# A change to a kernel

A Trainium2 kernel in raw Bass for eight cores. Each change is traced through the code before it is run; then its result is given, and at the end why.

## The inputs

From the reference program:

~~~python
kernel_name = 'mk_seq_preln_d1_jaxref_1024_10f608'
def setup_inputs(seed: int = 0):
    np.random.seed(seed)
    _w = jnp.asarray
    def _L0_attn_setup():
        import jax, jax.numpy as jnp
        import numpy as np
        DIM = 1024
        HEADS = 16
        DHEAD = 64
        INNER = HEADS * DHEAD
        B, N = (1, 2048)
        ROPE_BASE = 10000.0
        LN_EPS = 1e-05
        def rope_tables(seq_len, d, dtype):
            theta = 1.0 / ROPE_BASE ** (jnp.arange(0, d, 2, dtype=dtype) / d)
            pos = jnp.arange(seq_len, dtype=dtype)
            freqs = pos[:, None] * theta[None, :]
            emb = jnp.concatenate([freqs, freqs], axis=-1)
            return (jnp.cos(emb), jnp.sin(emb))
        def apply_rotary(x, cos, sin):
            x1, x2 = (x[..., ::2], x[..., 1::2])
            x_rot = jnp.stack([-x2, x1], axis=-1).reshape(x.shape)
            return x * cos + x_rot * sin
        key = jax.random.key(seed)
        ks = jax.random.split(key, 6)
        x = jax.random.normal(ks[0], (B, N, DIM), dtype=jnp.float32)
        gamma = jnp.ones((DIM,), dtype=jnp.float32)
        Wq = jax.random.normal(ks[1], (DIM, INNER), dtype=jnp.float32) * 0.02
        Wkv = jax.random.normal(ks[2], (DIM, 2 * INNER), dtype=jnp.float32) * 0.02
        W_bilinear = jnp.eye(DHEAD, dtype=jnp.float32)[None] + jax.random.normal(ks[3], (HEADS, DHEAD, DHEAD), dtype=jnp.float32) * 0.02
        Wo = jax.random.normal(ks[4], (INNER, DIM), dtype=jnp.float32) * 0.02
        return {'x': x, 'gamma': gamma, 'Wq': Wq, 'Wkv': Wkv, 'W_bilinear': W_bilinear, 'Wo': Wo}
    _L0_attn_in = _L0_attn_setup()
    def _L0_ffn_setup():
        import jax, jax.numpy as jnp
        import numpy as np
        B, S, D, H, E, K = (4, 1024, 1024, 2048, 8, 2)
        key = jax.random.key(seed)
        ks = jax.random.split(key, 5)
        s = 0.02
        return {'x': jax.random.normal(ks[0], (B, S, D), jnp.float32), 'W1': jax.random.normal(ks[1], (E, H, D), jnp.float32) * s, 'b1': jnp.zeros((E, H), jnp.float32), 'W2': jax.random.normal(ks[2], (E, D, H), jnp.float32) * s, 'b2': jnp.zeros((E, D), jnp.float32), 'Wg': jax.random.normal(ks[3], (E, D), jnp.float32) * s, 'bg': jnp.zeros((E,), jnp.float32)}
    _L0_ffn_in = _L0_ffn_setup()
    _d = {
        "L0_attn_x": _L0_attn_in["x"],
        "L0_attn_gamma": _L0_attn_in["gamma"],
        "L0_attn_Wq": _L0_attn_in["Wq"],
        "L0_attn_Wkv": _L0_attn_in["Wkv"],
        "L0_attn_W_bilinear": _L0_attn_in["W_bilinear"],
        "L0_attn_Wo": _L0_attn_in["Wo"],
        "L0_ffn_W1": _L0_ffn_in["W1"],
        "L0_ffn_b1": _L0_ffn_in["b1"],
        "L0_ffn_W2": _L0_ffn_in["W2"],
        "L0_ffn_b2": _L0_ffn_in["b2"],
        "L0_ffn_Wg": _L0_ffn_in["Wg"],
        "L0_ffn_bg": _L0_ffn_in["bg"],
    }
    _x0 = _d["L0_attn_x"]
    _d["L0_attn_x"] = jax.random.normal(jax.random.fold_in(jax.random.key(seed), 1), (4, 4096, 1024), dtype=_x0.dtype)
    del _x0
    return _d
~~~

## The kernel

This version passes the check below. Parts that the changes do not touch are left out, as marked.

~~~python
import itertools
import numpy as np
import ml_dtypes
from contextlib import ExitStack
import concourse.bass as bass
import concourse.mybir as mybir
from concourse.bass_utils import run_bass_kernel_spmd
F32 = mybir.dt.float32
BF16 = mybir.dt.bfloat16
U32 = mybir.dt.uint32
AF = mybir.ActivationFunctionType
ALU = mybir.AluOpType
AX = mybir.AxisListType
SEQ = 4096
OWN = 2048
D = 1024
H = 16
DH = 64
NPAIR = 8
HID = 2048
NEXP = 8
EPS = 1e-5
# ... lines 23 to 29 stand in the diff
VT = 384
NR = 6
KB = 1024
GUESS = 1593424000.0
SBUF_BYTES = 207 * 1024
class Arena:
    def __init__(self, nc, st):
        self.words = SBUF_BYTES // 4
        self.t = st.enter_context(nc.sbuf_tensor("arena", [128, self.words], F32))
        self.off = 0
        self.marks = []
    def _alloc(self, bytes_pp):
        off = (self.off + 63) // 64 * 64
        assert off + bytes_pp <= SBUF_BYTES, f"arena overflow: {off}+{bytes_pp}"
        self.off = off + bytes_pp
        return off
    def f32(self, cols, rows=128):
        off = self._alloc(cols * 4)
        return self.t[0:rows, off // 4: off // 4 + cols]
    def bf16(self, cols, rows=128):
        off = self._alloc(cols * 2 + (cols * 2) % 4)
        nw = (cols * 2 + 3) // 4
        return self.t[0:rows, off // 4: off // 4 + nw].bitcast(BF16)[:, 0:cols]
    def u32(self, cols):
        return self.f32(cols).bitcast(U32)
    def mark(self):
        self.marks.append(self.off)
    def reset(self):
        self.off = self.marks.pop()
class Sems:
    def __init__(self, nc, st):
        self.nc, self.st, self.of = nc, st, {}
    def __getitem__(self, name):
        if name not in self.of:
            self.of[name] = self.st.enter_context(self.nc.semaphore("s_" + name))
        return self.of[name]
def build_nc():
    nc = bass.Bass("TRN2", target_bir_lowering=False)
    dt = nc.dram_tensor
    x_roll = dt("x_roll", [SEQ, D], F32, kind="ExternalInput").ap()
    gamma = dt("gamma", [128, 8], F32, kind="ExternalInput").ap()
    wq = dt("wq", [D, D], F32, kind="ExternalInput").ap()
    wkv = dt("wkv", [D, 2 * D], F32, kind="ExternalInput").ap()
    wbt2 = dt("wbt2", [128, H * DH], F32, kind="ExternalInput").ap()
    wo = dt("wo", [128, 8 * D], F32, kind="ExternalInput").ap()
    w1t = dt("w1t", [NEXP, 128, 8 * HID], F32, kind="ExternalInput").ap()
    w2t = dt("w2t", [NEXP, 128, 16 * D], F32, kind="ExternalInput").ap()
    b1c = dt("b1c", [128, NEXP * (HID // 128)], F32, kind="ExternalInput").ap()
    b2 = dt("b2", [NEXP, D], F32, kind="ExternalInput").ap()
    wgt = dt("wgt", [128, 8 * NEXP], F32, kind="ExternalInput").ap()
    bg = dt("bg", [1, NEXP], F32, kind="ExternalInput").ap()
    costab = dt("costab", [128, SEQ], BF16, kind="ExternalInput").ap()
    sintab = dt("sintab", [128, SEQ], BF16, kind="ExternalInput").ap()
    identb = dt("identb", [128, 128], BF16, kind="ExternalInput").ap()
    ones128b = dt("ones128b", [128, 128], BF16, kind="ExternalInput").ap()
    onesrow_f = dt("onesrow_f", [1, 128], F32, kind="ExternalInput").ap()
    identf = dt("identf", [128, 128], F32, kind="ExternalInput").ap()
    iotas = dt("iotas", [128, 40], F32, kind="ExternalInput").ap()
    toks = dt("toks", [128, 16], U32, kind="ExternalInput").ap()
    blank = dt("blank", [CAP, XW // 2], F32, kind="ExternalInput").ap()
    trib = dt("trib", [128, 128], BF16, kind="ExternalInput").ap()
    xbuf = dt("xbuf", [NEXP * OWN, XW // 2], F32).ap()
    aod = dt("aod", [7, 128, OWN], BF16).ap()
    w1h = dt("w1h", [NEXP, 128, 8 * HID], BF16).ap()
    w2h = dt("w2h", [NEXP, 128, 16 * D], BF16).ap()
    out = dt("out", [OWN + CAP, D], F32, kind="ExternalOutput").ap()
    with ExitStack() as st:
        S = Sems(nc, st)
        A = Arena(nc, st)
        PB = st.enter_context(nc.psum_tensor("PB", [128, 4096], F32))
        pb = [PB[:, i * 512:(i + 1) * 512] for i in range(8)]
        pbT = PB[:, 3584:4096].bitcast(BF16)
        pbV = [PB[:, 0:512].bitcast(BF16), PB[:, 512:1024].bitcast(BF16)]
        c_ident = A.bf16(128)
        c_ones128b = A.bf16(128)
        c_onesrow = A.f32(128, rows=1)
# ... lines 106 to 118 left out
        s_bv = A.f32(16, rows=1)
# ... lines 120 to 141 left out
        a_qT = [None, A.bf16(OWN)]
# ... lines 143 to 146 left out
        a_qT[0] = A.bf16(OWN)
# ... lines 148 to 177 left out
        a_aoT = A.bf16(8 * OWN)
        xr_w = A.f32(16 * XW // 2)
        f_xr = xr_w.bitcast(BF16).rearrange("p (m f) -> p m f", f=XW)
        f_tail = xr_w.rearrange("p (m f) -> p m f", f=XW // 2)[:, :, D // 2:D // 2 + 4]
# ... lines 182 to 185 left out
        f_w2 = [A.bf16(16 * D), None]
        A.off = base + 135 * KB
        f_w1[1] = A.bf16(8 * HID)
        f_w2[1] = A.bf16(16 * D)
# ... lines 190 to 301 left out
        FILLED = [off for off in range(6, 128) if off % 32 not in (1, 2, 3)]
# ... lines 303 to 312 left out
        def pieces_due(q, off):
            if off not in FILLED:
                return 0
            n, span, at = piece_count(q), len(FILLED), FILLED.index(off)
            return (at + 1) * n // span - at * n // span
        def group_of(q):
            return (q + 1) // 2
        def piece_pe(e, q, kind, i, piece, last):
# ... lines 321 to 323 left out
            bank = pb[6 + u % 2]
# ... lines 325 to 386 left out
        def unit_dve(e, q, kind, i):
            toks = slice(i * 512, (i + 1) * 512)
# ... lines 389 to 394 left out
            bank = pb[6 + u % 2]
# ... lines 396 to 424 left out
            elif kind == "n":
                if q:
                    e.wait_ge(S["fu"], unit_no[q - 1, "t", 0] + 1)
                e.tensor_reduce(s_nm[:, i:i + 1], bank, axis=AX.X, op=ALU.max).then_inc(S["fe"], 1)
# ... lines 429 to 436 left out
        def turn_dve(e, q, kind, i, toks):
# ... lines 438 to 444 left out
            if kind == "r":
                if q >= 2 and i == 0:
                    e.wait_ge(S["sim"], 128 * (q - 1))
                e.tensor_tensor(out=a_kT[q % 2][:, toks], in0=a_t1[n % 3], in1=a_sw[n % 3],
                                op=ALU.add).then_inc(S["kt"], 1)
# ... lines 450 to 456 left out
            else:
# ... lines 458 to 460 left out
                e.tensor_tensor(out=a_qr[i % 2], in0=a_t1[n % 3], in1=a_sw[n % 3],
                                op=ALU.add).then_inc(S["qr"], 1)
# ... lines 463 to 490 left out
        def end_piece_pe(e, kind, i, piece, bank):
            m, oh = i // 2, i % 2
            if kind == "o":
# ... lines 494 to 498 left out
                return e.matmul(bank, a_aoT[:, piece * OWN + m * 128:piece * OWN + (m + 1) * 128],
                                r_wo[:, piece * D + oh * 512:piece * D + (oh + 1) * 512],
                                start=(piece == 0), stop=(piece == 6))
            if kind == "l":
                e.wait_ge(S["quo"], 29 + m // 4)
                return e.matmul(bank, a_aoT[:, 7 * OWN + m * 128:7 * OWN + (m + 1) * 128],
                                r_wo[:, 7 * D + oh * 512:7 * D + (oh + 1) * 512],
                                start=True, stop=True)
            if kind == "x":
                if piece == 0:
                    e.wait_ge(S["lap"], i + 1)
                for d in (2 * piece, 2 * piece + 1):
                    r = e.transpose(bank.bitcast(BF16)[:, d * 128:(d + 1) * 128],
                                    f_xr[:, i, d * 128:(d + 1) * 128], c_ident)
# ... lines 513 to 539 left out
        def end_unit_dve(e, kind, i):
# ... lines 541 to 551 left out
            bank = pb[6 + u % 2]
            if kind == "o":
                m, oh = i // 2, i % 2
                half = r_x[m % NR][:, oh * 512:(oh + 1) * 512]
                if oh == 0:
                    e.wait_ge(S[f"rx{m % NR}"], 16 * (m // NR + 1))
                e.wait_ge(S["fu"], u + 1)
                e.tensor_tensor(out=half, in0=half, in1=bank, op=ALU.add).then_inc(S["fe"], 1)
            elif kind == "l":
                m, oh = i // 2, i % 2
                half = r_x[m % NR][:, oh * 512:(oh + 1) * 512]
                emptied(e, 8, "o", i)
                e.wait_ge(S["fu"], u + 1)
                e.tensor_tensor(out=half, in0=half, in1=bank, op=ALU.add).then_inc(S["fe"], 1)
# ... lines 566 to 568 left out
                e.bn_stats(f_st[m % 2][:, oh * 6:oh * 6 + 6], half).then_inc(S["lst"], 1)
                if oh:
# ... lines 571 to 575 left out
            elif kind == "g":
                sl = slice(i * 8, (i + 1) * 8)
                e.wait_ge(S["fu"], u + 1)
                e.tensor_tensor(out=f_lg[:, sl], in0=bank[:, 0:8], in1=c_bg,
                                op=ALU.add).then_inc(S["fe"], 1)
# ... lines 581 to 586 left out
            else:
# ... lines 588 to 590 left out
                if i == 3:
                    e.tensor_reduce(f_cnt[:, 0:1], bank[:, 32:40], axis=AX.X,
# ... lines 593 to 595 left out
                e.tensor_tensor(out=f_p2, in0=bank[:, 0:32], in1=c_iota[:, 8:40],
                                op=ALU.add).then_inc(S["fe"], 1)
# ... lines 598 to 603 left out
        def root_end_dve(e, c, k):
            v, half, z, s1, s2 = f_rt[0], f_rt[1], f_rt[2:6], f_rt[6], f_rt[7]
            done = 12 * c
            if k == 0:
# ... lines 608 to 610 left out
                e.tensor_scalar(out=v, in0=f_mv[c % 2][:, 1:8:2], scalar1=EPS, scalar2=None,
                                op0=ALU.add).then_inc(S["lrt"], 1)
                e.wait_ge(S["lrt"], done + 1)
                e.tensor_scalar(out=half.bitcast(U32), in0=v.bitcast(U32), scalar1=1,
                                scalar2=None, op0=ALU.logical_shift_right).then_inc(S["lrt"], 1)
                e.wait_ge(S["lrt"], done + 2)
                e.tensor_scalar(out=z[0].bitcast(U32), in0=half.bitcast(U32), scalar1=-1.0,
                                scalar2=GUESS, op0=ALU.mult, op1=ALU.add).then_inc(S["lrt"], 1)
# ... lines 619 to 627 left out
            e.scalar_tensor_tensor(out=z[k], in0=s2, scalar=3.0 * factor * factor, in1=z[k - 1],
                                   op0=ALU.add, op1=ALU.mult).then_inc(S["lrt"], 1)
# ... lines 630 to 636 left out
        def choose_dve(e, g):
            m0, c0 = 4 * g, 32 * g
            csl = slice(c0, c0 + 32)
# ... lines 640 to 651 left out
            e.tensor_tensor(out=f_ms[:, csl], in0=f_m1[:, csl], in1=f_m2[:, csl],
                            op=ALU.add).then_inc(S["gms"], 1)
        def weigh_dve(e, g):
            m0 = 4 * g
            w1c, w2c = slice(m0, m0 + 4), slice(16 + m0, 20 + m0)
            e.wait_ge(S["gex"], g + 1)
            e.tensor_scalar(out=f_ex[:, m0:m0 + 4], in0=f_dl[:, m0:m0 + 4], scalar1=1.0,
                            scalar2=None, op0=ALU.add).then_inc(S["gw"], 1)
# ... lines 660 to 669 left out
        def place_dve(e, g):
            m0, csl = 4 * g, slice(32 * g, 32 * g + 32)
            emptied(e, 8, "p", g)
            for k, mk in enumerate((f_m1, f_m2)):
# ... lines 674 to 677 left out
                e.tensor_reduce(f_df[:, 4 * k:4 * k + 4], by_tile(f_pr), axis=AX.X,
                                op=ALU.add).then_inc(S["gdf"], 1)
# ... lines 680 to 682 left out
        def turned_act(e, m):
# ... lines 684 to 687 left out
            e.activation(out=f_tT[m % 2], in_=pb[6 + u % 2].bitcast(BF16),
# ... lines 689 to 693 left out
        def shift_dve(e, q, u, bank):
            def v(k):
                return s_bv[0:1, k:k + 1]
            e.tensor_reduce(s_bv[0:1, 0:2], bank[0:1, 0:256].rearrange("p (k t) -> p k t", k=2),
                            axis=AX.X, op=ALU.max).then_inc(S["fe"], 1)
# ... lines 699 to 704 left out
            e.tensor_scalar(out=v(4).bitcast(U32), in0=v(3).bitcast(U32), scalar1=532487669.0,
                            scalar2=None, op0=ALU.add).then_inc(S["bch"], 1)
            for k in range(2):
# ... lines 708 to 711 left out
                e.scalar_tensor_tensor(out=v(6 + 3 * k), in0=v(5 + 3 * k), scalar=v(2), in1=y,
                                       op0=ALU.mult, op1=ALU.add).then_inc(S["bch"], 1)
                e.wait_ge(S["bch"], done + 2)
                e.tensor_scalar(out=v(7 + 3 * k), in0=v(6 + 3 * k),
                                scalar1=0.5 if k == 0 else -0.5,
                                scalar2=0.0 if k == 0 else SHIFT, op0=ALU.mult,
                                op1=ALU.add).then_inc(S["bch"], 1)
# ... lines 719 to 758 left out
        def lift_pe(e, t):
# ... lines 760 to 762 left out
            for d in range(8):
                r = e.transpose(
                    PB[:, (t % 4) * 512:(t % 4 + 1) * 512].bitcast(BF16)[:, d * 128:(d + 1) * 128],
                    n_xn[t % 4][:, d * 128:(d + 1) * 128], c_ident)
            r.then_inc(S["nlt"], 1)
        def first_values_pe(e, tile):
            j, half = tile // 2, tile % 2
# ... lines 770 to 772 left out
            if half == 0 and j >= 2:
                e.wait_ge(S["v0e"], j - 1)
            for d in range(8):
                r = e.matmul(pb[4 + j % 2][:, half * 256:(half + 1) * 256],
                             a_xnT[:, d, tile * 128:(tile + 1) * 128],
                             a_wv[:, d * 256:(d + 1) * 256], start=(d == 0), stop=(d == 7))
            if half:
                r.then_inc(S["v0"], 1)
        def first_values_act(e, j):
# ... lines 782 to 784 left out
            e.activation(out=values_of(0, j), in_=pb[4 + j % 2].rearrange(
                "p (b k f) -> p b k f", k=2, f=64), func=AF.Copy).then_inc(S["v0e"], 1)
        def begin_pe(e):
            e.wait_ge(S["c_ident"], 16)
# ... lines 789 to 848 left out
        def const_act(e):
            e.dma_start(out=c_ident, in_=identb[:]).then_inc(S["c_ident"], 16)
# ... lines 851 to 862 left out
        def cast_pool(e, p, first, last):
            for k in range(16 * NEXP):
                s = 7 * k + 3
                if p * 128 + first <= s < p * 128 + last:
                    ex, src, dst = (k // 16, w1t, w1h) if k % 16 < 8 else (k // 16, w2t, w2h)
                    cols = slice(k % 8 * 2048, (k % 8 + 1) * 2048)
                    e.wait_ge(S["av"], s)
                    e.dma_start(out=dst[ex][:, cols], in_=src[ex][:, cols]).then_inc(
# ... lines 871 to 897 left out
        def scores_pe(e, n):
# ... lines 899 to 904 left out
            for hp in range(2):
                r = e.matmul(pb[(n % 2) * 2 + hp],
# ... lines 907 to 910 left out
        def values_pe(e, n):
# ... lines 912 to 917 left out
            for hp in range(2):
# ... lines 919 to 921 left out
                r = e.matmul(pb[4 + hp], a_v[p // 2 % 2][:, v0:v0 + 128],
# ... lines 923 to 970 left out
        def attn_act(e):
# ... lines 972 to 990 left out
            e.activation(out=a_rec[64:128, :], in_=pb[5][0:64, :], func=AF.Copy).then_inc(
                S["aex"], 1)
            e.activation(out=a_av[0:64, :], in_=pb[4][0:64, :], func=AF.Copy).then_inc(
                S["aex"], 1)
            e.activation(out=a_av[64:128, :], in_=pb[5][64:128, :], func=AF.Copy).then_inc(
                S["aex"], 1)
            e.wait_ge(S["cast"], 16 * 16 * NEXP)
            e.dma_start(out=f_w2[0], in_=w2h[0]).then_inc(S["wa2"], 16)
# ... lines 999 to 1005 left out
        def divide_dve(e, c, k):
            p, qc = c // 4, c % 4
            if k == 0:
# ... lines 1009 to 1011 left out
                if c == 31:
                    e.tensor_copy(a_rec[0:64, :], pb[4][64:128, :]).then_inc(S["aev"], 2)
                    return
                e.tensor_copy(a_rec[0:64, :], pb[4][64:128, :])
                e.tensor_copy(a_av[0:64, :], pb[4][0:64, :]).then_inc(S["aev"], 1)
                e.tensor_copy(a_rec[64:128, :], pb[5][0:64, :])
                e.tensor_copy(a_av[64:128, :], pb[5][64:128, :]).then_inc(S["aev"], 1)
                return
            part = slice((k - 1) * 128, k * 128)
# ... lines 1021 to 1023 left out
            e.reciprocal(a_rec[:, part], a_rec[:, part]).then_inc(S["rec"], 1)
            if k < 4:
                return
            if c >= 27:
                dst = a_aoT[:, p * OWN + qc * 512:p * OWN + (qc + 1) * 512]
# ... lines 1029 to 1062 left out
        def attn_sp(e):
            for p in range(7):
                steps, left = filling(p)
                for off in range(128):
# ... lines 1067 to 1072 left out
                    for kind, i, piece, last in steps[off]:
                        if last and kind in "kq":
                            swap_dma(e, p + 1, kind, i)
                        if last and p == 6 and kind == "k" and i == 7:
                            e.wait_ge(S["ao0"], 16 * 12)
                            e.wait_ge(S["ao1"], 16 * 12)
                            for k in range(6):
                                e.dma_start(out=a_aoT[:, k * OWN:(k + 1) * OWN],
# ... lines 1081 to 1083 left out
            e.dma_start(out=a_aoT[:, 6 * OWN:6 * OWN + 3 * 512],
# ... lines 1085 to 1106 left out
        def end_pool(e):
# ... lines 1108 to 1111 left out
            for g in range(4):
# ... lines 1113 to 1115 left out
                for m in range(4 * g, 4 * g + 4):
                    for k in range(2):
                        e.indirect_dma_start(
                            out=xbuf[:], out_offset=bass.IndirectOffsetOnAxis(
                                ap=f_du[k][:, m:m + 1], axis=0),
                            in_=xr_w[:, m * XW // 2:(m + 1) * XW // 2],
                            in_offset=None).then_inc(S["sc"], 16)
        with nc.Block("attn") as blk:
            def sp(e):
                begin_sp(e)
                attn_sp(e)
            def pool(e):
                e.dma_start(out=c_wbt, in_=wbt2[:]).then_inc(S["wbt"], 16)
                weights_pool(e, 0)
                e.dma_start(out=c_wg, in_=wgt[:]).then_inc(S["cwg"], 16)
                begin_pool(e)
                for q in range(1, NPAIR):
                    weights_pool(e, q)
                    e.wait_ge(S["fu"], unit_no[q - 1, "n", 1] + 1)
                    for ex in ((q,) if q < 7 else (7, 0)):
                        e.dma_start(out=xbuf[ex * OWN:ex * OWN + CAP, :],
                                    in_=blank[:]).then_inc(S["fill"], 16)
                    if q >= 2:
                        cast_pool(e, q - 2, 108, 128)
                cast_pool(e, 6, 0, 128)
                end_pool(e)
            def act(e):
                begin_act(e)
                attn_act(e)
            def pe(e):
                begin_pe(e)
                attn_pe(e)
            def dve(e):
                begin_dve(e)
                attn_dve(e)
            blk.sync(sp)
            blk.gpsimd(pool)
            blk.scalar(act)
            blk.tensor(pe)
            blk.vector(dve)
        A.off = base
        f_xT = A.bf16(8 * CAP)
        f_hT = A.bf16(16 * CAP)
        f_y = [A.f32(D) for _ in range(NY)]
        f_b2 = [[None, None], [None, A.f32(512)]]
        assert A.off <= base + 49 * KB
        A.off = base + 81 * KB
        f_rows = A.f32(NJ * XW // 2)
        f_rowb = f_rows.bitcast(BF16).rearrange("p (j f) -> p j f", f=XW)
        f_rowt = f_rows.rearrange("p (j f) -> p j f", f=XW // 2)[:, :, D // 2:D // 2 + 4]
        f_b2[0] = [A.f32(512) for _ in range(2)]
        f_b2[1][0] = A.f32(512)
        f_tok = [A.u32(NJ) for _ in range(2)]
        f_wsel = [A.f32(NJ) for _ in range(2)]
        f_wtmp = A.f32(NJ)
        assert A.off <= base + 99 * KB
        A.off = base
        g_res = [A.f32(D) for _ in range(12)]
        A.off = base + 81 * KB
        g_res += [A.f32(D) for _ in range(4)]
        g_comb = A.f32(128)
        g_comb2 = A.f32(128)
        A.off = base + 135 * KB
        g_lnT = A.bf16(8 * OWN)
        g_hT = A.bf16(16 * 512)
# ... lines 1181 to 1195 stand in the diff
                    e.dma_start(out=f_b2[ex % 2][oh],
                                in_=b2[ex:ex + 1, oh * 512:(oh + 1) * 512].broadcast_to(
# ... lines 1198 to 1204 stand in the diff
                    e.wait_ge(S["yb"], k + 1)
                    if j == 0:
                        for b in range(NY):
# ... lines 1208 to 1243 stand in the diff
            e.dma_start(out=f_w2[1], in_=w2h[1]).then_inc(S["wb2"], 16)
            for ex in range(NEXP):
                for g in range(2):
                    for hf in range(16):
                        n = (ex * 2 + g) * 16 + hf
                        e.wait_ge(S["hmm"], n + 1)
                        if g == 0 and hf == 0 and ex:
                            e.wait_ge(S["ymm"], 2 * NJ * ex)
# ... lines 1252 to 1270 stand in the diff
                e.wait_ge(S["xev"], NJ * (ex + 1))
                for g in range(2):
                    for hf in range(16):
                        n = (ex * 2 + g) * 16 + hf
                        if n >= 4:
# ... lines 1276 to 1289 stand in the diff
                            e.wait_ge(S["ya"], k - 3)
# ... lines 1291 to 1311 stand in the diff
                e.tensor_copy(f_tok[ex % 2], f_rowt[:, :, 0].bitcast(U32)).then_inc(S["tok"], 1)
                e.scalar_tensor_tensor(out=f_wtmp, in0=f_rowt[:, :, 1], scalar=float(ex),
                                       in1=f_rowt[:, :, 2], op0=ALU.is_equal,
                                       op1=ALU.mult).then_inc(S["wt"], 1)
                e.wait_ge(S["wt"], ex + 1)
                e.tensor_tensor(out=f_wsel[ex % 2], in0=f_wtmp, in1=f_rowt[:, :, 3],
                                op=ALU.add).then_inc(S["wsel"], 1)
                e.wait_ge(S[f"b2{ex % 2}"], 32 * (ex // 2 + 1))
                for j in range(NJ):
# ... lines 1321 to 1336 stand in the diff
            e.wait_ge(S["fu"], UNITS)
            for m in range(16):
                e.dma_start(out=g_res[m], in_=out[m * 128:(m + 1) * 128, :]).then_inc(
                    S["drs"], 16)
            e.wait_ge(S["gtr"], 16)
            for ex in range(NEXP):
                if ex >= 2:
                    e.wait_ge(S["dyev"], 32 * (ex - 1))
                e.dma_start(out=g_b2[ex % 2],
                            in_=b2[ex:ex + 1, :].broadcast_to((128, D))).then_inc(
                                S[f"db2{ex % 2}"], 16)
            for m in range(16):
                e.wait_ge(S["dyev"], 7 * 32 + 2 * (m + 1))
                e.dma_start(out=out[m * 128:(m + 1) * 128, :], in_=g_res[m]).then_inc(
                    S["dout"], 16)
            e.wait_ge(S["dout"], 16 * 16)
        def dense_pool(e):
            e.wait_ge(S["sc"], 16 * 32)
            for ex in range(1, NEXP):
                e.wait_ge(S["dh"], ex * 64)
                e.dma_start(out=f_w1[0], in_=w1t[ex]).then_inc(S["dw1"], 16)
                e.wait_ge(S["dyev"], ex * 32)
                e.dma_start(out=f_w2[0], in_=w2t[ex]).then_inc(S["dw2"], 16)
        def dense_act(e):
            for ex in range(NEXP):
                for tc in range(4):
                    for hf in range(16):
                        n = (ex * 4 + tc) * 16 + hf
                        e.wait_ge(S["dhmm"], n + 1)
                        if hf == 0 and n:
                            e.wait_ge(S["dymm"], (ex * 4 + tc) * 8)
                        e.activation(out=g_hT[:, hf * 512:(hf + 1) * 512], in_=pb[hf % 4],
                                     func=AF.Relu,
                                     bias=c_b1[:, ex * 16 + hf:ex * 16 + hf + 1]).then_inc(
                                         S["dh"], 1)
        def dense_pe(e):
            emptied(e, 8, "p", 3)
            e.wait_ge(S["sc"], 16 * 32)
            for m in range(16):
                if m:
                    e.wait_ge(S["dlev"], m)
                for d in range(8):
                    r = e.transpose(pbT[:, d * 128:(d + 1) * 128],
                                    f_xr[:, m, d * 128:(d + 1) * 128], c_ident)
                r.then_inc(S["gtr"], 1)
            for ex in range(NEXP):
                if ex:
                    e.wait_ge(S["dw1"], 16 * ex)
                else:
                    e.wait_ge(S["wa1"], 16)
                for tc in range(4):
                    for hf in range(16):
                        n = (ex * 4 + tc) * 16 + hf
                        if n >= 4:
                            e.wait_ge(S["dh"], n - 3)
                        elif n == 0:
                            e.wait_ge(S["dlev"], 16)
                        for d in range(8):
                            r = e.matmul(
                                pb[hf % 4],
                                f_w1[0][:, d * HID + hf * 128:d * HID + (hf + 1) * 128],
                                g_lnT[:, d * OWN + tc * 512:d * OWN + (tc + 1) * 512],
# ... lines 1399 to 1405 left out
                    for m4 in range(4):
                        m = tc * 4 + m4
                        for oh in range(2):
                            k = (ex * 4 + tc) * 8 + m4 * 2 + oh
                            b = 4 + (m4 * 2 + oh) % 4
                            if k >= 4:
                                e.wait_ge(S["dyb"], k - 3)
                            for hf in range(16):
                                r = e.matmul(
                                    pb[b],
                                    g_hT[:, hf * 512 + m4 * 128:hf * 512 + (m4 + 1) * 128],
                                    f_w2[0][:, hf * D + oh * 512:hf * D + (oh + 1) * 512],
                                    start=(hf == 0), stop=(hf == 15))
                            r.then_inc(S["dymm"], 1)
        def dense_dve(e):
            w1b = f_w[:, 0:16].unsqueeze(2).broadcast_to((128, 16, 8))
            w2b = f_w[:, 16:32].unsqueeze(2).broadcast_to((128, 16, 8))
            e.wait_ge(S["gw"], 16)
            e.tensor_tensor(out=by_tile(g_comb), in0=by_tile(f_m1), in1=w1b, op=ALU.mult)
            e.tensor_tensor(out=by_tile(g_comb2), in0=by_tile(f_m2), in1=w2b,
                            op=ALU.mult).then_inc(S["dc"], 1)
            e.wait_ge(S["dc"], 1)
            e.tensor_tensor(out=g_comb, in0=g_comb, in1=g_comb2, op=ALU.add).then_inc(S["dc"], 1)
            e.wait_ge(S["dc"], 2)
            for m in range(16):
                e.wait_ge(S["gtr"], m + 1)
                e.tensor_copy(
                    g_lnT.rearrange("p (d c) -> p d c", d=8)[:, :, m * 128:(m + 1) * 128],
                    pbT.rearrange("p (d c) -> p d c", d=8)).then_inc(S["dlev"], 1)
            for ex in range(NEXP):
                for m in range(16):
                    for oh in range(2):
                        k = ex * 32 + m * 2 + oh
                        e.wait_ge(S["dymm"], k + 1)
                        if k == 0:
                            e.wait_ge(S["drs"], 16 * 16)
                        if k % 32 == 0:
                            e.wait_ge(S[f"db2{ex % 2}"], 16 * (ex // 2 + 1))
                        if oh == 0 and k:
                            e.wait_ge(S["dyev"], k)
                        e.tensor_tensor(out=g_t[:, oh * 512:(oh + 1) * 512],
                                        in0=g_b2[ex % 2][:, oh * 512:(oh + 1) * 512],
                                        in1=pb[4 + (m * 2 + oh) % 4],
                                        op=ALU.add).then_inc(S["dyb"], 1)
                        e.wait_ge(S["dyb"], k + 1)
                        e.scalar_tensor_tensor(
                            out=g_res[m][:, oh * 512:(oh + 1) * 512],
                            in0=g_t[:, oh * 512:(oh + 1) * 512],
                            scalar=g_comb[:, m * 8 + ex:m * 8 + ex + 1],
                            in1=g_res[m][:, oh * 512:(oh + 1) * 512],
                            op0=ALU.mult, op1=ALU.add).then_inc(S["dyev"], 1)
        with nc.Block("ffn") as blk:
            def most_tokens(e):
                e.wait_ge(S["flag"], 1)
                return e.value_load(f_flag[0:1, 0:1])
            def sp(e):
                n = most_tokens(e)
# ... lines 1463 to 1493 stand in the diff
            blk.tensor(pe)
            blk.vector(dve)
    return nc
def _host_constants():
    i = np.arange(0, DH, 2, dtype=np.float64) / DH
    theta = 1.0 / (10000.0 ** i)
    pos = np.arange(SEQ, dtype=np.float64)
    ang = pos[None, :] * theta[(np.arange(128) % 32)][:, None]
    cosfm = np.cos(ang).astype(np.float32)
    sinfm = np.sin(ang).astype(np.float32)
    identb = np.eye(128, dtype=np.float32)
    sinfm[0::2] *= -1.0
    bf = lambda a: np.ascontiguousarray(a.astype(ml_dtypes.bfloat16))
    return dict(costab=bf(cosfm), sintab=bf(sinfm), identb=bf(identb),
                ones128b=bf(np.ones((128, 128), np.float32)),
                onesrow_f=np.ones((1, 128), np.float32),
                identf=identb.copy(),
                iotas=np.tile(np.concatenate([np.arange(8), np.tile(np.arange(8) * OWN, 4)])[
                    None, :].astype(np.float32), (128, 1)),
                toks=np.ascontiguousarray((np.arange(16)[None, :] * 128 + np.arange(128)[
                    :, None]).astype(np.uint32)),
                blank=_blank_rows(),
                trib=bf(np.triu(np.ones((128, 128), np.float32), 1)))
def _blank_rows():
    a = np.zeros((CAP, XW // 2), np.float32)
    a[:, D // 2 + 1] = -1.0
    a.view(np.uint32)[:, D // 2] = OWN + np.arange(CAP)
    return a
def make_in_maps(L0_attn_x, L0_attn_gamma, L0_attn_Wq, L0_attn_Wkv, L0_attn_W_bilinear,
                 L0_attn_Wo, L0_ffn_W1, L0_ffn_b1, L0_ffn_W2, L0_ffn_b2, L0_ffn_Wg,
                 L0_ffn_bg):
    C = np.ascontiguousarray
    x = np.asarray(L0_attn_x, dtype=np.float32)
    consts = _host_constants()
    A = np.asarray(L0_attn_W_bilinear, np.float32).transpose(0, 2, 1)
    wb_half = C(A.transpose(1, 0, 2).reshape(64, H * DH))
    wbt2 = np.concatenate([wb_half, wb_half], axis=0)
    shared = dict(
        gamma=C(np.asarray(L0_attn_gamma, np.float32).reshape(8, 128).T),
        wq=C(np.asarray(L0_attn_Wq, np.float32)),
        wkv=C(np.asarray(L0_attn_Wkv, np.float32)),
        wbt2=C(wbt2),
        wo=C(np.asarray(L0_attn_Wo, np.float32).reshape(8, 128, D)
             .transpose(1, 0, 2).reshape(128, 8 * D)),
        w1t=C(np.asarray(L0_ffn_W1, np.float32).transpose(0, 2, 1)
              .reshape(NEXP, 8, 128, HID).transpose(0, 2, 1, 3)
              .reshape(NEXP, 128, 8 * HID)),
        w2t=C(np.asarray(L0_ffn_W2, np.float32).transpose(0, 2, 1)
              .reshape(NEXP, 16, 128, D).transpose(0, 2, 1, 3)
              .reshape(NEXP, 128, 16 * D)),
        b1c=C(np.asarray(L0_ffn_b1, np.float32).reshape(NEXP, HID // 128, 128)
              .transpose(2, 0, 1).reshape(128, NEXP * (HID // 128))),
        b2=C(np.asarray(L0_ffn_b2, np.float32)),
        wgt=C(np.asarray(L0_ffn_Wg, np.float32).T.reshape(8, 128, NEXP)
              .transpose(1, 0, 2).reshape(128, 8 * NEXP)),
        bg=C(np.asarray(L0_ffn_bg, np.float32)[None, :]),
# ... lines 1550 to 1552 left out
    for core in range(8):
        s, o = core // 2, core % 2
        xo = x[s, o * OWN:(o + 1) * OWN]
        xr = x[s, (1 - o) * OWN:(2 - o) * OWN]
        m = dict(shared)
        m["x_roll"] = C(np.concatenate([xo, xr], axis=0))
        own_sl = slice(o * OWN, (o + 1) * OWN)
        oth_sl = slice((1 - o) * OWN, (2 - o) * OWN)
        m["costab"] = C(np.concatenate([consts["costab"][:, own_sl],
                                        consts["costab"][:, oth_sl]], axis=1))
        m["sintab"] = C(np.concatenate([consts["sintab"][:, own_sl],
                                        consts["sintab"][:, oth_sl]], axis=1))
# ... lines 1565 to 1567 left out
def kernel(**inputs):
# ... lines 1569 to 1574 left out
    for core in range(8):
        s, o = core // 2, core % 2
        outp[s, o * OWN:(o + 1) * OWN] = res.results[core]["out"][0:OWN]
    return outp
~~~

## The check

Each version is built for the chip and then run in the instruction-level simulator with its race detector on. The run must end, and the outputs must be finite and agree with the reference within bounds. A version can fail by a data race, a semaphore race, a deadlock, NaN or inf, wrong values, a read of memory that it has not written, or a refusal by the build. The simulator fills memory that was never written with NaN and refuses most reads of bytes that still belong to an earlier tile. The race detector takes semaphore waits and drains, with what follows from them, as order. Queue order serves between TensorE's matmuls and transposes, except in the row-tile case below; on another engine it does not order a compute instruction's write after an earlier compute instruction's read, whatever the distance. It also counts as data races, when nothing orders them, two engines on one PSUM bank and 32-partition quadrant, reads included; two matmuls from different row tiles of one tiling mode into one bank and quadrant; and two Pool instructions in which different Q7 cores both read or both write the same 16 partitions, the cores being counted from each operand's start partition. A wait on an engine's compute instruction covers its earlier compute instructions. Most reads of SBUF or PSUM bytes last written under another tensor's name are refused, padding included.

## Change 1, to the kernel above

~~~diff
--- before.py
+++ after.py
@@ -23,7 +23,6 @@
 SHIFT = 40.0
 CAP = 640
 NJ = CAP // 128
-HC = CAP // 2
 NY = 4
 XW = D + 8
 NP = 7
@@ -1181,15 +1180,18 @@
         g_b2 = [A.f32(D) for _ in range(2)]
         g_t = A.f32(D)
         assert A.off <= SBUF_BYTES, A.off
-        def slots_sp(e):
+        def slots_sp(e, cap):
+            part = cap - 512
             e.wait_ge(S["sc"], 16 * 32)
             for ex in range(NEXP):
                 if ex:
                     e.wait_ge(S["xtr"], NJ * ex)
                     e.wait_ge(S["wsel"], ex)
-                e.dma_start(out=f_rows.rearrange("p (j f) -> p j f", f=XW // 2),
-                            in_=xbuf[ex * OWN:ex * OWN + CAP, :].rearrange(
+                e.dma_start(out=f_rows.rearrange("p (j f) -> p j f", f=XW // 2)[:, 0:4, :],
+                            in_=xbuf[ex * OWN:ex * OWN + 512, :].rearrange(
                                 "(j p) f -> p j f", p=128)).then_inc(S["rows"], 16)
+                e.dma_start(out=f_rows.rearrange("p (j f) -> p j f", f=XW // 2)[0:part, 4, :],
+                            in_=xbuf[ex * OWN + 512:ex * OWN + cap, :]).then_inc(S["rows"], 16)
                 if ex >= 2:
                     e.wait_ge(S["ya"], 2 * NJ * (ex - 1))
                 for oh in range(2):
@@ -1198,7 +1200,7 @@
                                     (128, 512))).then_inc(S[f"b2{ex % 2}"], 16)
         def uses(b, n):
             return (n + NY - 1 - b) // NY
-        def slots_pool(e):
+        def slots_pool(e, cap):
             for ex in range(NEXP):
                 for j in range(NJ):
                     k = ex * NJ + j
@@ -1208,36 +1210,41 @@
                             e.wait_ge(S[f"ysc{b}"], 16 * uses(b, k))
                         if ex == 0:
                             stored(e)
+                    rows = 128 if j < 4 else cap - 512
                     e.indirect_dma_start(
                         out=out[:], out_offset=bass.IndirectOffsetOnAxis(
-                            ap=f_tok[ex % 2][:, j:j + 1], axis=0),
-                        in_=f_y[k % NY], in_offset=None,
+                            ap=f_tok[ex % 2][0:rows, j:j + 1], axis=0),
+                        in_=f_y[k % NY][0:rows, :], in_offset=None,
                         compute_op=ALU.add).then_inc(S[f"ysc{k % NY}"], 16)
             for b in range(NY):
                 e.wait_ge(S[f"ysc{b}"], 16 * uses(b, NEXP * NJ))
-        def turn_slots_pe(e, ex, j):
+        def turn_slots_pe(e, ex, j, cap):
             k = ex * NJ + j
+            rows = 128 if j < 4 else cap - 512
             if j == 0:
-                e.wait_ge(S["rows"], 16 * (ex + 1))
+                e.wait_ge(S["rows"], 32 * (ex + 1))
             if k >= 2:
                 e.wait_ge(S["xev"], k - 1)
             for d in range(8):
-                r = e.transpose(pbV[k % 2][:, d * 128:(d + 1) * 128],
-                                f_rowb[:, j, d * 128:(d + 1) * 128], c_ident)
+                r = e.transpose(pbV[k % 2][:, d * rows:(d + 1) * rows],
+                                f_rowb[0:rows, j, d * 128:(d + 1) * 128],
+                                c_ident[0:rows, 0:rows])
             r.then_inc(S["xtr"], 1)
-        def turn_slots_act(e, ex, j):
+        def turn_slots_act(e, ex, j, cap):
             k = ex * NJ + j
+            rows = 128 if j < 4 else cap - 512
             e.wait_ge(S["xtr"], k + 1)
             if j == 0 and ex:
                 e.wait_ge(S["hmm"], 32 * ex)
-            e.activation(out=f_xT.rearrange("p (d c) -> p d c", d=8)[
-                :, :, j * 128:(j + 1) * 128],
-                in_=pbV[k % 2].rearrange("p (d c) -> p d c", d=8),
+            e.activation(out=f_xT[:, 0:8 * cap].rearrange("p (d c) -> p d c", d=8)[
+                :, :, j * 128:j * 128 + rows],
+                in_=pbV[k % 2][:, 0:8 * rows].rearrange("p (d c) -> p d c", d=8),
                 func=AF.Copy).then_inc(S["xev"], 1)
-        def slots_act(e):
+        def slots_act(e, cap):
+            half = cap // 2
             stored(e)
             for j in range(NJ):
-                turn_slots_act(e, 0, j)
+                turn_slots_act(e, 0, j, cap)
             e.wait_ge(S["fu"], UNITS)
             e.wait_ge(S["sc"], 16 * 32)
             e.dma_start(out=f_w1[1], in_=w1h[1]).then_inc(S["wb1"], 16)
@@ -1252,19 +1259,21 @@
                             if ex + 1 < NEXP:
                                 e.dma_start(out=f_w2[(ex + 1) % 2], in_=w2h[ex + 1]).then_inc(
                                     S["wb2" if ex % 2 == 0 else "wa2"], 16)
-                        e.activation(out=f_hT[:, hf * CAP + g * HC:hf * CAP + (g + 1) * HC],
-                                     in_=pb[n % 4][:, 0:HC], func=AF.Relu,
+                        c = hf * cap + g * half
+                        e.activation(out=f_hT[:, c:c + half],
+                                     in_=pb[n % 4][:, 0:half], func=AF.Relu,
                                      bias=c_b1[:, ex * 16 + hf:ex * 16 + hf + 1]).then_inc(
                                          S["h"], 1)
                 if ex + 2 < NEXP:
                     e.dma_start(out=f_w1[ex % 2], in_=w1h[ex + 2]).then_inc(
                         S["wa1" if ex % 2 == 0 else "wb1"], 16)
                 for j in range(NJ if ex + 1 < NEXP else 0):
-                    turn_slots_act(e, ex + 1, j)
-        def slots_pe(e):
+                    turn_slots_act(e, ex + 1, j, cap)
+        def slots_pe(e, cap):
+            half = cap // 2
             emptied(e, 8, "p", 3)
             for j in range(NJ):
-                turn_slots_pe(e, 0, j)
+                turn_slots_pe(e, 0, j, cap)
             for ex in range(NEXP):
                 wsem = "wb" if ex % 2 else "wa"
                 e.wait_ge(S[wsem + "1"], 16 * (ex // 2 + 1))
@@ -1276,14 +1285,26 @@
                             e.wait_ge(S["h"], n - 3)
                         for d in range(8):
                             r = e.matmul(
-                                pb[n % 4][:, 0:HC],
+                                pb[n % 4][:, 0:half],
                                 f_w1[ex % 2][:, d * HID + hf * 128:d * HID + (hf + 1) * 128],
-                                f_xT[:, d * CAP + g * HC:d * CAP + (g + 1) * HC],
+                                f_xT[:, d * cap + g * half:d * cap + (g + 1) * half],
                                 start=(d == 0), stop=(d == 7))
                         r.then_inc(S["hmm"], 1)
                 e.wait_ge(S[wsem + "2"], 16 * (ex // 2 + 1))
                 for j in range(NJ):
-                    e.wait_ge(S["h"], ex * 32 + (16 if (j + 1) * 128 <= HC else 32))
+                    e.wait_ge(S["h"], ex * 32 + (16 if (j + 1) * 128 <= half else 32))
+                    if j == 4 and cap == 576:
+                        k = (ex * NJ + j) * 2
+                        e.wait_ge(S["ya"], k - 2)
+                        for hf in range(16):
+                            for oh in range(2):
+                                r = e.matmul(
+                                    pb[4 + (k + oh) % 4][oh * 64:(oh + 1) * 64, :],
+                                    f_hT[:, hf * cap + 512:(hf + 1) * cap],
+                                    f_w2[ex % 2][:, hf * D + oh * 512:hf * D + (oh + 1) * 512],
+                                    start=(hf == 0), stop=(hf == 15))
+                        r.then_inc(S["ymm"], 2)
+                        continue
                     for oh in range(2):
                         k = (ex * NJ + j) * 2 + oh
                         if k >= 4:
@@ -1291,21 +1312,21 @@
                         for hf in range(16):
                             r = e.matmul(
                                 pb[4 + k % 4],
-                                f_hT[:, hf * CAP + j * 128:hf * CAP + (j + 1) * 128],
+                                f_hT[:, hf * cap + j * 128:hf * cap + (j + 1) * 128],
                                 f_w2[ex % 2][:, hf * D + oh * 512:hf * D + (oh + 1) * 512],
                                 start=(hf == 0), stop=(hf == 15))
                         r.then_inc(S["ymm"], 1)
                     if ex + 1 < NEXP:
                         if j == 1:
                             e.wait_ge(S["h"], ex * 32 + 32)
-                            turn_slots_pe(e, ex + 1, 0)
+                            turn_slots_pe(e, ex + 1, 0, cap)
                         elif j in (2, 3):
-                            turn_slots_pe(e, ex + 1, 2 * j - 3)
-                            turn_slots_pe(e, ex + 1, 2 * j - 2)
-        def slots_dve(e):
+                            turn_slots_pe(e, ex + 1, 2 * j - 3, cap)
+                            turn_slots_pe(e, ex + 1, 2 * j - 2, cap)
+        def slots_dve(e, cap):
             stored(e)
             for ex in range(NEXP):
-                e.wait_ge(S["rows"], 16 * (ex + 1))
+                e.wait_ge(S["rows"], 32 * (ex + 1))
                 if ex >= 2:
                     for b in range(NY):
                         e.wait_ge(S[f"ysc{b}"], 16 * uses(b, NJ * (ex - 1)))
@@ -1321,16 +1342,21 @@
                     t = ex * NJ + j
                     if t >= NY:
                         e.wait_ge(S[f"ysc{t % NY}"], 16 * (t // NY))
+                    rows = 128 if j < 4 else cap - 512
                     for oh in range(2):
                         k = t * 2 + oh
                         e.wait_ge(S["ymm"], k + 1)
-                        e.tensor_tensor(out=f_y[t % NY][:, oh * 512:(oh + 1) * 512],
-                                        in0=f_b2[ex % 2][oh],
-                                        in1=pb[4 + k % 4], op=ALU.add).then_inc(S["ya"], 1)
+                        src, at = pb[4 + k % 4][0:rows, :], slice(0, rows)
+                        if rows == 64:
+                            at = slice(oh * 64, (oh + 1) * 64)
+                            src = pb[4 + k % 4][at, :]
+                        e.tensor_tensor(out=f_y[t % NY][0:rows, oh * 512:(oh + 1) * 512],
+                                        in0=f_b2[ex % 2][oh][at, :],
+                                        in1=src, op=ALU.add).then_inc(S["ya"], 1)
                     e.wait_ge(S["wsel"], ex + 1)
                     e.wait_ge(S["ya"], 2 * t + 2)
-                    e.tensor_scalar(out=f_y[t % NY], in0=f_y[t % NY],
-                                    scalar1=f_wsel[ex % 2][:, j:j + 1], scalar2=None,
+                    e.tensor_scalar(out=f_y[t % NY][0:rows, :], in0=f_y[t % NY][0:rows, :],
+                                    scalar1=f_wsel[ex % 2][0:rows, j:j + 1], scalar2=None,
                                     op0=ALU.mult).then_inc(S["yb"], 1)
         def dense_sp(e):
             stored(e)
@@ -1463,31 +1489,46 @@
                 with e.If(n > CAP):
                     dense_sp(e)
                 with e.Else():
-                    slots_sp(e)
+                    with e.If(n > 576):
+                        slots_sp(e, CAP)
+                    with e.Else():
+                        slots_sp(e, 576)
             def pool(e):
                 n = most_tokens(e)
                 with e.If(n > CAP):
                     dense_pool(e)
                 with e.Else():
-                    slots_pool(e)
+                    with e.If(n > 576):
+                        slots_pool(e, CAP)
+                    with e.Else():
+                        slots_pool(e, 576)
             def act(e):
                 n = most_tokens(e)
                 with e.If(n > CAP):
                     dense_act(e)
                 with e.Else():
-                    slots_act(e)
+                    with e.If(n > 576):
+                        slots_act(e, CAP)
+                    with e.Else():
+                        slots_act(e, 576)
             def pe(e):
                 n = most_tokens(e)
                 with e.If(n > CAP):
                     dense_pe(e)
                 with e.Else():
-                    slots_pe(e)
+                    with e.If(n > 576):
+                        slots_pe(e, CAP)
+                    with e.Else():
+                        slots_pe(e, 576)
             def dve(e):
                 n = most_tokens(e)
                 with e.If(n > CAP):
                     dense_dve(e)
                 with e.Else():
-                    slots_dve(e)
+                    with e.If(n > 576):
+                        slots_dve(e, CAP)
+                    with e.Else():
+                        slots_dve(e, 576)
             blk.sync(sp)
             blk.gpsimd(pool)
             blk.scalar(act)
~~~

### Trace

1. Hunks, in the order of the diff.
 - Constants: `HC` goes, `CAP = 640` and `NJ = 5` stay.
 - `slots_sp`: the `f_rows` load becomes two DMAs, each +16 on `rows`; the second fills `[0:part, 4, :]`.
 - `slots_pool`: the scatter takes `rows` partitions of `f_tok`, `f_y`.
 - `turn_slots_pe` and `turn_slots_act`: `rows`-wide transposes through `pbV` (banks 0, 1) into `f_xT`; `rows` waits are 32 per expert.
 - `slots_act`, `slots_pe`: strides `cap`, `half`; for cap 576 a new j = 4 block in banks 4 to 7, `ymm` +2.
 - `slots_dve`: partial operands for j = 4.
 - Engine bodies: nested `If(n > 576)`.

2. `rows`. Can a wait pass on a mixed count? At ex = 0 the two DMAs give 32, and PE and DVE wait for 32. The ex = 1 pair is issued only after `xtr` ≥ 5 and `wsel` ≥ 1, both of which come after their engine waited for 32. The total can therefore never exceed 32 until both readers have passed. At ex = 7 the wait is 256 = 8 × 32, the full sum. The skill's DMA page warns about two DMAs sharing a semaphore, but only for a wait below the full total. This closes.

3. Load shapes. Cap 640: part = 128, destination [128, 516], source rows 512 to 639. Cap 576: part = 64, destination [64, 516], source rows 512 to 575. The first DMA is [128, 4, 516] both sides. Partitions come from dim 0. For WAR, the old tile is read by PE (covered by `xtr`) and by DVE (`tok`, `wt`, `wsel`, with `wsel` last and waited for).

4. With cap 576, partitions 64 to 127 of `f_rows` slot 4 are not loaded. Who reads them? DVE still runs `e.tensor_copy(f_tok[ex % 2], f_rowt[:, :, 0].bitcast(U32))` and the two weight instructions over all 128 partitions and all 5 slots. The bytes are 4 × 2064 + 2048 = 10304 to 10320 past the start of `f_rows` (base + 81 KB). They are in the one tensor `arena`, so the name does not change. Earlier uses of that region by the attention block stand in lines left out. Whether each byte was written cannot be shown from the printed lines. `base` is at most about 8 KB, since `f_w2[1]` ends at base + 199 KB of 207 KB, so the attention phase shares a tightly used arena.

5. Consequences of step 4. Ordering: an old write there had to precede the previous version's whole-tile load, which SP issued at the same point, after `sc`. DVE waits on `rows` from the same SP point, so it is ordered too. Values: leftover finite data gives `is_equal` 0 or 1 times a finite number plus a finite number. The results for partitions 64 to 127 of column 4 are never used: the scatter takes `f_tok[..][0:rows, j:j + 1]` and the scaling takes `f_wsel[..][0:rows, j:j + 1]`, both with rows = 64. Never-written bytes would hurt. This stays as the open risk.

6. Transposes, cap 576, j = 4: input [64, 128], identity [64, 64], output [128, 64] at `pbV[k % 2][:, d * 64:(d + 1) * 64]`. Eight of them fill 512 bf16 columns of one bank, each run even and 4-byte aligned. They use 64 rows, unlike the neighbours' 128. Can that lose order in a bank? For k = 4, `xev` ≥ 3 holds, so the k = 2 contents of bank 0 were read out; the next transposes into bank 0, k = 6, wait `xev` ≥ 5, and the hidden matmuls wait `xev` ≥ 5. Semaphores order every same-bank pair.

7. ACT reads `pbV[k % 2][:, 0:8 * rows]` as [128, 8, 64] and writes `f_xT[:, 0:4608]` as d, c of 576, columns 512 to 575. Columns 0 to 511 come from j = 0 to 3. The hidden matmul reads `d * cap + g * half`, 288 wide: 0 to 287 and 288 to 575. All written. The output of 288 fp32 fits a bank.

8. Hidden to second layer. ACT writes `c = hf * cap + g * half`; the last is 15 × 576 + 288 + 288 = 9216, within 16 × 640. The j = 0 and 1 waits: 128 and 256 ≤ 288, so 16; they read columns up to 255, from g = 0. For j = 2, 384 > 288, so 32. Correct. For cap 640, half = 320 gives the former code.

9. New j = 4 block. ex = 0: k = 8, waits `ya` ≥ 6. Result 8 goes to bank 4, last used by result 4 (needs `ya` ≥ 5); result 9 goes to bank 5, last used by result 5 (needs 6). One wait covers both. DVE may still read results 6 and 7 in banks 6 and 7, which are not touched. ex = 3: k = 38, banks 6 and 7, `ya` ≥ 36. ex = 7: k = 78, `ya` ≥ 76. DVE reaches those values from j ≤ 3 alone, so there is no cycle.

10. Are the interleaved groups safe? The oh = 0 group is in one bank at partitions 0:64, the oh = 1 group in the next bank at 64:128. The zero region is one bank and its quadrants, so neither `start` clears the other. K = 128 for both, so there is one row tile and two column tiles; the start at 64 with 64 output partitions is one of the column starts the skill's TensorE page allows. Whether the builder infers the position is not printed; the skill gives column from the output's start partition.

11. `ymm`: the last matmul adds 2, making 8 + 2 = 10 per expert, as `2 * NJ * ex` requires. DVE's wait k + 1 = 9 is met by the jump to 10, and a wait on the last TensorE instruction covers the earlier ones. An increment of 2 on a compute instruction already occurs at `S["aev"], 2`. The `continue` skips the ordinary `oh` loop below it, and also the turn calls, which j = 4 never had.

12. DVE for 64 rows. oh = 0: inputs at partitions 0:64, output 0:64. oh = 1: `f_b2` and PSUM both at 64:128, output `f_y[..][0:64, 512:1024]`. There is one SBUF and one PSUM input with equal starts. A move between partition halves is the form already used in `e.tensor_copy(a_rec[0:64, :], pb[4][64:128, :])`. The data match: matmul row r of the 64 lies in partition 64 + r and lands in row r. `ya` gets 2 per tile; the scaling waits `ya` ≥ 2t + 2.

13. Scatter: 64 indices and 64 rows, +16, so the `uses` counts hold. The tokens of one expert are distinct, blank ones included (`OWN + np.arange(CAP)`). At j = 0 all four `ysc` counts are awaited before another expert's accumulate, so no two accumulates meet on one row.

14. Branches. All five engines load the same flag and take the same leg. With n ≤ 576 every rank is below 576, so no token is dropped. `HC` appears in no printed line after the change. Each inner `Else` directly follows its `If`.

15. Weighing. Counts, banks, strides and operands close for both caps. The riskiest new access is the interleaved j = 4 matmul pair; it closes by `e.wait_ge(S["ya"], k - 2)` and separate banks. What remains is the full-height read of `f_rowt` over unloaded rows, harmless if the attention phase had left finite data in those bytes, with results cut off by `[0:rows, j:j + 1]`. The forecast is a pass, with an uninitialised read as the main doubt.

Verdict before the run: it passes the check (chance of passing: 79 in 100).

### Result

The version passed the check. It also gave the right result on a Trainium2 chip.

## Why change 1 passed

A near version failed with a data race:

~~~text
PsumBankConflict: PSUM bank conflict (core 0): PE WRITE(PB) and the earlier DVE READ(PB) both use PSUM bank 4, partitions 64-95, and nothing orders them: the earlier instruction is DVE instruction #1446 and engine PE is only synchronized with DVE instructions through #1445.
Prior Instruction I-39274 : DVE TensorTensor out=[dt.float32@arena_set+9680:[[52992, 64], [1, 512]]] in=[dt.float32@arena_set+3416816:[[52992, 64], [1, 512]], dt.float32@PB_set+264192:[[4096, 64], [1, 512]]] op=AluOpType.add  update:S[s_ya]++1
[cut]
~~~

From that version to this one:

~~~diff
--- before.py
+++ after.py
@@ -1300,5 +1300,5 @@
                             for oh in range(2):
                                 r = e.matmul(
-                                    pb[4 + k % 4][oh * 64:(oh + 1) * 64, :],
+                                    pb[4 + (k + oh) % 4][oh * 64:(oh + 1) * 64, :],
                                     f_hT[:, hf * cap + 512:(hf + 1) * cap],
                                     f_w2[ex % 2][:, hf * D + oh * 512:hf * D + (oh + 1) * 512],
@@ -1349,6 +1349,6 @@
                         src, at = pb[4 + k % 4][0:rows, :], slice(0, rows)
                         if rows == 64:
-                            src, at = pb[4 + 2 * t % 4], slice(oh * 64, (oh + 1) * 64)
-                            src = src[at, :]
+                            at = slice(oh * 64, (oh + 1) * 64)
+                            src = pb[4 + k % 4][at, :]
                         e.tensor_tensor(out=f_y[t % NY][0:rows, oh * 512:(oh + 1) * 512],
                                         in0=f_b2[ex % 2][oh][at, :],
~~~

The delicate place is the `j == 4` block for cap 576: two results come from one block, while later tiles guard their banks with a count that assumes one result per bank in rotation. At ex 0, k = 8. `pb[4 + (k + oh) % 4]` puts result 8 in bank 4 and result 9 in bank 5. The next users are k = 12 and k = 13, whose wait on `ya` at `k - 3` asks for 9 and 10, exactly through the reads of results 8 and 9. On entry, `e.wait_ge(S["ya"], k - 2)` asks for 6, which covers results 4 and 5.

The near version used `pb[4 + k % 4]` for both halves, and DVE read both from `pb[4 + 2 * t % 4]`. Result 9 then sat in bank 4, partitions 64 to 127, and `ya` ≥ 9 at k = 12 did not cover it. The message fits: PB offset 264192 = 64 × 4096 + 2048 is partition 64, bank 4, and PE is synchronized one DVE instruction short, through #1445 and not #1446. The writer is likely k = 12; the printed part does not identify it. The message states the bank-and-quadrant rule, and the Trainium skill's PSUM page gives it for the chip too. The near version has no chip result here.

The trace in hindsight. The forecast was right. Step 9 decided it, with separate banks and the wait at `k - 2`. Step 3 is right on the first DMA: it is [128, 4, 516] on both sides, since its source is rearranged by `"(j p) f -> p j f"` with p = 128. Step 9 recounts correctly, but covers only entry to the block: it never counts the next writers, k = 12 and 13 against `ya` 9 and 10, which is where the near version broke. Step 10 left the builder's tile position open; the passing run and the right chip result settle that it works here. Steps 4 and 5 rested on left-out lines about earlier writes to the unloaded rows; the pass shows that the checker found no unwritten read there.

To carry over. When a change makes one block produce several results in a rotation of PSUM banks, count the semaphore waits of the next writers of each bank as well as the block's own entry wait, because a `k - 3` wait holds only while each result keeps its own bank in turn.
